# Order of the ScalarE steps in the feed-forward stage that also finishes the last batch's transposed rows

A Trainium2 kernel in raw Bass, reviewed for correctness before it was run.

## The reference

~~~python
import numpy as np
import jax
import jax.numpy as jnp
def _softmax(x, axis=-1):
    return jax.nn.softmax(x, axis=axis)
def _gelu(x):
    return jax.nn.gelu(x, approximate=True)
def _silu(x):
    return jax.nn.silu(x)
def _sigmoid(x):
    return jax.nn.sigmoid(x)
def _layernorm(x, axis=-1, eps=1e-05):
    m = jnp.mean(x, axis=axis, keepdims=True)
    v = jnp.var(x, axis=axis, keepdims=True)
    return (x - m) / jnp.sqrt(v + eps)
def _scatter_add(tgt, idx, src, axis=0):
    return tgt.at[idx].add(src)
def _segment_sum(src, seg, n):
    return jax.ops.segment_sum(src, seg, n)
kernel_name = 'mk_lm_tower_d1_tok_ids1024_r4_bb5fb0'
def setup_inputs(seed: int=0):
    np.random.seed(seed)
    _w = jnp.asarray
    def _rec_inputs():
        import jax
        import jax.numpy as jnp
        _rk = jax.random.key(seed)
        x = jax.random.randint(jax.random.fold_in(_rk, 1), (8, 512), 0, 200, jnp.int32)
        return x
    x = _rec_inputs()
    def _L0_tok_setup():
        import jax, jax.numpy as jnp
        import numpy as np
        NUM_LEVELS = 32
        SCALE = 0.15
        OPEN_TOKENS = jnp.array([40, 91, 123], dtype=jnp.int32)
        CLOSE_TOKENS = jnp.array([41, 93, 125], dtype=jnp.int32)
        def _compute_levels(token_ids, num_levels):
            is_open = (token_ids[..., None] == OPEN_TOKENS).any(-1)
            is_close = (token_ids[..., None] == CLOSE_TOKENS).any(-1)
            delta = is_open.astype(jnp.int32) - is_close.astype(jnp.int32)
            def step(lvl, d):
                lvl = jnp.clip(lvl + d, 0, num_levels - 1)
                return (lvl, lvl)
            init = jnp.zeros(token_ids.shape[0], dtype=jnp.int32)
            _, levels = jax.lax.scan(step, init, delta.T)
            return levels.T
        key = jax.random.key(seed)
        k1, k2 = jax.random.split(key)
        token_ids = jax.random.randint(k1, (8, 2048), 0, 200, dtype=jnp.int32)
        level_emb = jax.random.normal(k2, (NUM_LEVELS, 256), dtype=jnp.float32)
        return {'token_ids': token_ids, 'level_emb': level_emb}
    _L0_tok_all = _L0_tok_setup()
    _L0_tok_in = {k: v for k, v in _L0_tok_all.items() if k in ('level_emb',)}
    del _L0_tok_all
    def _L0_attn_setup():
        import jax, jax.numpy as jnp
        import numpy as np
        N_EMBD = 256
        N_HEAD = 16
        key = jax.random.key(seed)
        k1, k2, k3 = jax.random.split(key, 3)
        B, T, C = (4, 512, N_EMBD)
        x = jax.random.normal(k1, (B, T, C), dtype=jnp.float32)
        w_attn = jax.random.normal(k2, (C, 3 * C), dtype=jnp.float32) * C ** (-0.5)
        w_proj = jax.random.normal(k3, (C, C), dtype=jnp.float32) * C ** (-0.5)
        return {'x': x, 'w_attn': w_attn, 'w_proj': w_proj}
    _L0_attn_all = _L0_attn_setup()
    _L0_attn_in = {k: v for k, v in _L0_attn_all.items() if k in ('w_attn', 'w_proj')}
    del _L0_attn_all
    def _L0_ffn_setup():
        import jax, jax.numpy as jnp
        import numpy as np
        B, S, D_MODEL, D_HIDDEN = (4, 512, 256, 1024)
        def act_quant(x):
            scale = 127.0 / jnp.clip(jnp.max(jnp.abs(x), axis=-1, keepdims=True), 1e-05)
            return jnp.clip(jnp.round(x * scale), -128, 127) / scale
        def weight_quant(w):
            scale = 1.0 / jnp.clip(jnp.mean(jnp.abs(w)), 1e-05)
            return jnp.clip(jnp.round(w * scale), -1, 1) / scale
        def bit_linear(x, w):
            xq = x + jax.lax.stop_gradient(act_quant(x) - x)
            wq = w + jax.lax.stop_gradient(weight_quant(w) - w)
            return jnp.einsum('bsd,hd->bsh', xq, wq)
        def depthwise_conv1d(x_bcl, w, b):
            y = jax.lax.conv_general_dilated(x_bcl, w, window_strides=(1,), padding=[(1, 1)], dimension_numbers=('NCH', 'OIH', 'NCH'), feature_group_count=x_bcl.shape[1])
            return y + b[None, :, None]
        key = jax.random.key(seed)
        ks = jax.random.split(key, 5)
        lim1 = 1.0 / np.sqrt(D_MODEL)
        lim2 = 1.0 / np.sqrt(D_HIDDEN)
        limc = 1.0 / np.sqrt(3.0)
        return {'x': jax.random.normal(ks[0], (B, S, D_MODEL), dtype=jnp.float32), 'w1': jax.random.uniform(ks[1], (D_HIDDEN, D_MODEL), jnp.float32, -lim1, lim1), 'conv_w': jax.random.uniform(ks[2], (D_HIDDEN, 1, 3), jnp.float32, -limc, limc), 'conv_b': jax.random.uniform(ks[3], (D_HIDDEN,), jnp.float32, -limc, limc), 'w2': jax.random.uniform(ks[4], (D_MODEL, D_HIDDEN), jnp.float32, -lim2, lim2)}
    _L0_ffn_all = _L0_ffn_setup()
    _L0_ffn_in = {k: v for k, v in _L0_ffn_all.items() if k in ('w1', 'conv_w', 'conv_b', 'w2')}
    del _L0_ffn_all
    return {'x': x, 'L0_tok_level_emb': _L0_tok_in['level_emb'], 'L0_attn_w_attn': _L0_attn_in['w_attn'], 'L0_attn_w_proj': _L0_attn_in['w_proj'], 'L0_ffn_w1': _L0_ffn_in['w1'], 'L0_ffn_conv_w': _L0_ffn_in['conv_w'], 'L0_ffn_conv_b': _L0_ffn_in['conv_b'], 'L0_ffn_w2': _L0_ffn_in['w2']}
def reference(x, L0_tok_level_emb, L0_attn_w_attn, L0_attn_w_proj, L0_ffn_w1, L0_ffn_conv_w, L0_ffn_conv_b, L0_ffn_w2):
    import jax
    import jax.numpy as jnp
    def _L0_tok_ref(token_ids, level_emb):
        import jax, jax.numpy as jnp
        import numpy as np
        NUM_LEVELS = 32
        SCALE = 0.15
        OPEN_TOKENS = jnp.array([40, 91, 123], dtype=jnp.int32)
        CLOSE_TOKENS = jnp.array([41, 93, 125], dtype=jnp.int32)
        def _compute_levels(token_ids, num_levels):
            is_open = (token_ids[..., None] == OPEN_TOKENS).any(-1)
            is_close = (token_ids[..., None] == CLOSE_TOKENS).any(-1)
            delta = is_open.astype(jnp.int32) - is_close.astype(jnp.int32)
            def step(lvl, d):
                lvl = jnp.clip(lvl + d, 0, num_levels - 1)
                return (lvl, lvl)
            init = jnp.zeros(token_ids.shape[0], dtype=jnp.int32)
            _, levels = jax.lax.scan(step, init, delta.T)
            return levels.T
        levels = _compute_levels(token_ids, NUM_LEVELS)
        hierarchy_pos = level_emb[levels]
        return hierarchy_pos * SCALE
    def _L0_attn_ref(x, w_attn, w_proj):
        import jax, jax.numpy as jnp
        import numpy as np
        N_EMBD = 256
        N_HEAD = 16
        B, T, C = x.shape
        H = N_HEAD
        hs = C // H
        qkv = x @ w_attn
        q, k, v = jnp.split(qkv, 3, axis=-1)
        q = q.reshape(B, T, H, hs).transpose(0, 2, 1, 3)
        k = k.reshape(B, T, H, hs).transpose(0, 2, 1, 3)
        v = v.reshape(B, T, H, hs).transpose(0, 2, 1, 3)
        wei = jnp.einsum('bhqd,bhkd->bhqk', q, k) * hs ** (-0.5)
        causal = jnp.tril(jnp.ones((T, T), dtype=bool))
        wei = jnp.where(causal[None, None], wei, -jnp.inf)
        wei = jax.nn.softmax(wei, axis=-1)
        y = jnp.einsum('bhqk,bhkd->bhqd', wei, v)
        y = y.transpose(0, 2, 1, 3).reshape(B, T, C)
        return y @ w_proj
    def _L0_ffn_ref(x, w1, conv_w, conv_b, w2):
        import jax, jax.numpy as jnp
        import numpy as np
        B, S, D_MODEL, D_HIDDEN = (4, 512, 256, 1024)
        def act_quant(x):
            scale = 127.0 / jnp.clip(jnp.max(jnp.abs(x), axis=-1, keepdims=True), 1e-05)
            return jnp.clip(jnp.round(x * scale), -128, 127) / scale
        def weight_quant(w):
            scale = 1.0 / jnp.clip(jnp.mean(jnp.abs(w)), 1e-05)
            return jnp.clip(jnp.round(w * scale), -1, 1) / scale
        def bit_linear(x, w):
            xq = x + jax.lax.stop_gradient(act_quant(x) - x)
            wq = w + jax.lax.stop_gradient(weight_quant(w) - w)
            return jnp.einsum('bsd,hd->bsh', xq, wq)
        def depthwise_conv1d(x_bcl, w, b):
            y = jax.lax.conv_general_dilated(x_bcl, w, window_strides=(1,), padding=[(1, 1)], dimension_numbers=('NCH', 'OIH', 'NCH'), feature_group_count=x_bcl.shape[1])
            return y + b[None, :, None]
        h = bit_linear(x, w1)
        h = depthwise_conv1d(h.transpose(0, 2, 1), conv_w, conv_b)
        h = h.transpose(0, 2, 1)
        h = jax.nn.silu(h)
        return bit_linear(h, w2)
    h = _L0_tok_ref(x, L0_tok_level_emb)
    h = h + _L0_attn_ref(_layernorm(h, axis=-1), L0_attn_w_attn, L0_attn_w_proj)
    h = h + _L0_ffn_ref(_layernorm(h, axis=-1), L0_ffn_w1, L0_ffn_conv_w, L0_ffn_conv_b, L0_ffn_w2)
    return h
_drawn_inputs = setup_inputs
def setup_inputs(seed=0):
    import zlib
    import numpy as np
    out = dict(_drawn_inputs(seed))
    spreads = {}
    factors = {}
    for name, (base, spread) in spreads.items():
        noise = np.random.default_rng([zlib.crc32(name.encode()), seed]).standard_normal(out[name].shape)
        drawn = base * np.exp(spread * noise) if base else spread * noise
        out[name] = jnp.asarray(drawn.astype(out[name].dtype))
    for name, factor in factors.items():
        out[name] = (out[name] * factor).astype(out[name].dtype)
    return out
~~~

## The kernel before

This version deadlocked:

~~~text
DeadlockException: Deadlock detected!
simulate(): machine quiescent with 6 timeline(s) still parked — deadlock:
  core 0 I-1006: parked on SemWait { wait: SyncWait { sync_type: semaphore, id: 185, ant_name: Some("xt_ready"), wait_mode: sem_ge_imm, wait_value: Some(16), wait_reg: None }, receive_overhead_ns: 12 }
  core 0 I-2047: parked on SemWait { wait: SyncWait { sync_type: semaphore, id: 186, ant_name: Some("p_psum"), wait_mode: sem_ge_imm, wait_value: Some(25), wait_reg: None }, receive_overhead_ns: 4 }
  core 0 I-3434: parked on SemWait { wait: SyncWait { sync_type: semaphore, id: 187, ant_name: Some("tap_mid"), wait_mode: sem_ge_reg, wait_value: None, wait_reg: Some("DVE_tmp_3431") }, receive_overhead_ns: 7 }
  core 0 I-3721: parked on SemWait { wait: SyncWait { sync_type: semaphore, id: 200, ant_name: Some("out_ready"), wait_mode: sem_ge_reg, wait_value: None, wait_reg: Some("SP_tmp_68") }, receive_overhead_ns: 0 }
  core 0 I-3805: parked on SemWait { wait: SyncWait { sync_type: semaphore, id: 110, ant_name: Some("side_ready"), wait_mode: sem_ge_reg, wait_value: None, wait_reg: Some("Pool_tmp_2584") }, receive_overhead_ns: 8 }
  core 0 I-3834: parked on DeviceAcquire { device: Engine { engine: DVE, component: WAIT_STAGE }, role: OTHER, parts: DeviceParts { mask: 65535, mode: 0 } }
  Core 0: ACT waits for PE, PE waits for ACT.
  The program has branches, so an instruction said to be still to come may never run.
[cut]
~~~

Parts that the change does not touch are left out, as marked.

~~~python
from contextlib import ExitStack
import concourse.bass as bass
from concourse import mybir
ALU = mybir.AluOpType
ACT = mybir.ActivationFunctionType
AX_X = mybir.AxisListType.X
F32 = mybir.dt.float32
BF16 = mybir.dt.bfloat16
F16 = mybir.dt.float16
I32 = mybir.dt.int32
P = 128
B, T = 8, 512
D = 256
H, HD = 16, 16
L = 32
HID = 1024
TT = T // P
DC = D // P
HC = HID // P
QH = P // L
SC = H // QH
SIDE = (1, 2, 3)
EMB_SCALE = 0.15
LN_EPS = 1e-5
QMAX = 127.0
CLIP = 1e-5
ROUND = 12582912.0
LIFT = 256.0
FAR = -(2.0 ** 100)
FINITE = 3.0e38
OPEN = (40.0, 91.0, 123.0)
CLOSE = (41.0, 93.0, 125.0)
KB = len(OPEN + CLOSE) * B
C_ID, C_LEV, C_HEAD8, C_HEAD4, C_SUB1, C_SUB2 = 0, P, P + 1, P + 9, P + 13, P + 14
C_TOKEN, C_SIGN = P + 15, P + 16
C_ALL = P + 24
# ... lines 37 to 65 left out
def build(nc, x, level_emb, w_attn, w_proj, w1, conv_w, conv_b, w2, cf, ck, out):
    with ExitStack() as ctx:
        def sb(name, shape, dt):
            return ctx.enter_context(nc.sbuf_tensor(name, shape, dt))
        def sem(name):
            return ctx.enter_context(nc.semaphore(name))
        bank = [ctx.enter_context(nc.psum_tensor(f"bank{n}", [P, 512], F32)) for n in range(8)]
# ... lines 73 to 384 left out
                    if live[2]:
                        expand(i + 2, c)
                if rows_left:
                    turn_x(B - 1, 0)
                    turn_x(B - 1, 1)
                    pe.wait_ge(s["xt_ready"], 2 * B)
                for t in range(TT):
                    contract(i, par, t)
                for c in range(2):
                    if live[3]:
                        expand(i + 3, c)
            for half in range(2):
                for t in (2 * half, 2 * half + 1):
                    gather_values(B - 2, 0, t)
                for c in (2 * half, 2 * half + 1):
                    score_cols(B - 1, c)
            for u in range(2):
                turn_y(B - 2, 0, u)
            for u in range(2):
                turn_x(B - 4, u)
            pe.wait_ge(s["wq_ready"], 2)
            pe.wait_ge(s["exp_ready"], SC * B)
            pe.wait_ge(s["row_max_ready"], TT * B)
            for c in range(4):
                expand(0, c)
            for u in range(2):
                project(B - 2, u)
            for t in range(TT):
                gather_values(B - 1, 1, t)
            expand(0, 4)
            expand(0, 5)
            for u in range(2):
                turn_y(B - 1, 1, u)
            for u in range(2):
                turn_x(B - 3, u)
            expand(0, 6)
            expand(0, 7)
            for u in range(2):
                project(B - 1, u)
            expand(1, 0)
            expand(1, 1)
            for c in range(2, 6):
                expand(1, c)
            for u in range(2):
                turn_x(B - 2, u)
            pe.wait_ge(s["yt_ready"], 2 * B)
            turn_top(0)
            spread_scale(0, 0)
            expand(1, 6)
            expand(1, 7)
            expand(2, 0)
            expand(2, 1)
            feed(0, 0, rows_left=True)
            with pe.Fori(1, B - 4, 2) as i:
                for k in range(2):
                    feed(i + k, 1 - k)
            feed(B - 3, 1)
            feed(B - 2, 0)
            contract_last()
        @block.scalar
        def _(act):
            act.wait_ge(s["ck_in"], 32)
            nc.scalar.activation(tab_rows[3 * L:P, :], r1[3 * L:P, :], ACT.Copy).then_inc(s["low_ready"], 1)
            nc.scalar.activation(head_rows[:, :], r2[0:2 * H, :], ACT.Copy).then_inc(s["low_ready"], 1)
            act.wait_ge(s["xhat_tp"], 1)
            nc.scalar.activation(xhat_t[:, :, :].rearrange("p c l -> p (c l)"), bank[7][:, 0:D],
                                 ACT.Copy).then_inc(s["xhat_ready"], 1)
            act.wait_ge(s["qk_psum"], 1)
            nc.scalar.activation(q_t[:, :, :].rearrange("p c l -> p (c l)"), bank[0][:, 0:D],
                                 ACT.Copy, scale=float(HD) ** -0.5).then_inc(s["q_ready"], 1)
            act.wait_ge(s["w1_in"], 16)
            nc.scalar.activation(w1t[:, :, :].rearrange("p c d -> p (c d)"), w1_raw,
                                 ACT.Abs, accum_out=wsum[:, 0:1]).then_inc(s["wabs"], 1)
            act.wait_ge(s["w2_in"], 16)
            nc.scalar.activation(w2t[:, :, :].rearrange("p c d -> p (c d)"), w2_raw,
                                 ACT.Abs, accum_out=wsum[:, 1:2]).then_inc(s["wabs"], 1)
            def put_max(b):
                act.wait_ge(s["neg_psum"], b + 1)
                nc.scalar.activation(neg_t[:, :], bank[2][0:2 * H, 0:T // 2].bitcast(BF16),
                                     ACT.Copy).then_inc(s["neg_ready"], 1)
            def exponent(b, r, c):
                act.wait_ge(s["score_cols"], SC * b + c + 1)
                nc.scalar.activation(expo[r][:, c, :], bank[2 + (c + 1) % 2][:, :], ACT.Exp).then_inc(s["exp_ready"], 1)
            def put_yt(b, u):
                act.wait_ge(s["yt_psum"], 2 * b + u + 1)
                nc.scalar.activation(y_t[:, u, :, :, :].rearrange("p t c k -> p (t c k)"), bank[4 + u][:, :],
                                     ACT.Copy).then_inc(s["yt_ready"], 1)
            def put_h1(b, u):
                act.wait_ge(s["h1_psum"], 2 * b + u + 1)
                nc.scalar.activation(at(h1, b, slice(2 * u, 2 * u + 2), slice(None)),
                                     bank[6 + u][:, :].rearrange("p (t d) -> p t d", d=D), ACT.Copy).then_inc(s["h1_ready"], 1)
            def layer_norm(b, t):
                if t == 0:
                    act.wait_ge(s["rstd_ready"], 2 * b + 2)
                    act.sem_inc(s["rows_gate"], 1)
                nc.scalar.activation(xn[:, t, :], at(h1, b, t, slice(None)), ACT.Identity, bias=st[:, 6, t:t + 1],
                                     scale=st[:, 5, t:t + 1]).then_inc(s["xn_ready"], 1)
            def round_up(b, t):
                act.wait_ge(s["qs_chain"], 4 * b + 4)
                wait(act, s["x_hi_ready"], TT * b)
                nc.scalar.activation(xr[:, t, :], xn[:, t, :], ACT.Identity, bias=round_col[:, :],
                                     scale=st[:, 11, t:t + 1]).then_inc(s["xr_ready"], 1)
            def put_xt(b, u):
                act.wait_ge(s["xt_psum"], 2 * b + u + 1)
                lo, hi = 2 * u * P, (2 * u + 2) * P
                dst = (xs_t[:, :, b, lo:hi] if isinstance(b, int)
                       else xs_t[:, :, bass.ds(b, 1), lo:hi].rearrange("p k o t -> p k (o t)"))
                nc.scalar.activation(dst.rearrange("p k (t m) -> p t k m", m=P),
                                     bank[6 + u][:, :].bitcast(F16).rearrange("p (t k m) -> p t k m", t=2, k=2 * DC),
                                     ACT.Copy).then_inc(s["xt_ready"], 1)
            def attend(i, par):
                live = stages(i)
                if live[2]:
                    exponent(i + 2, par, 0)
                    exponent(i + 2, par, 1)
                for t in range(TT):
                    if live[0]:
                        layer_norm(i, t)
                if live[2]:
                    exponent(i + 2, par, 2)
                    exponent(i + 2, par, 3)
                for u in range(2):
                    if live[1]:
                        put_yt(i + 1, u)
                for u in range(2):
                    if live[-1]:
                        put_xt(i - 1, u)
                for t in range(TT):
                    if live[0]:
                        round_up(i, t)
                for u in range(2):
                    if live[1]:
                        put_h1(i + 1, u)
                if live[3]:
                    put_max(i + 3)
            def round_weights(n, v):
                act.wait_ge(s["wscaled"], 2)
                nc.scalar.activation(v, v, ACT.Identity, bias=round_col[:, :],
                                     scale=winv[:, n:n + 1]).then_inc(s["w_rounded"], 1)
            attend(-3, 1)
            exponent(0, 0, 0)
            exponent(0, 0, 1)
            round_weights(0, w1_raw)
            exponent(0, 0, 2)
            exponent(0, 0, 3)
            round_weights(1, w2_raw)
            put_max(1)
            attend(-1, 1)
            attend(0, 0)
            with act.Fori(1, B - 4, 2) as i:
                for k in range(2):
                    attend(i + k, 1 - k)
            def left_tap(b, r, c):
                act.wait_ge(s["p_psum"], HC * b + c + 1)
                if c == SIDE[0]:
                    wait(act, s["side_added"], len(SIDE) * b)
                nc.scalar.activation(side[:, SIDE.index(c), 1:T], bank[c % 4][:, 0:T - 1], ACT.Copy,
                                     scale=cws[:, c, 0:1]).then_inc(s["side_ready"], 1)
            def middle_tap(b, r, c):
                act.wait_ge(s["p_psum"], HC * b + c + 1)
                if c % 2 == 0:
                    wait(act, s["silu_ready"], 4 * b + c // 2 - 1)
                nc.scalar.activation(pre[:, c % 4, :], bank[c % 4][:, :], ACT.Identity, bias=cb[:, c:c + 1],
                                     scale=cws[:, c, 1:2]).then_inc(s["tap_mid"], 1)
            def put_o(b, r, t):
                act.wait_ge(s["o_psum"], TT * b + 2 * (t // 2) + 2)
                wait(act, s["out_ready"], b)
                nc.scalar.activation(o_copy[:, t, :], bank[6 + t // 2][:, (t % 2) * D:(t % 2 + 1) * D], ACT.Copy,
                                     scale=ht[:, r, 4, t:t + 1]).then_inc(s["o_copied"], 1)
            def taps(b, r, q):
                for c in (2 * q, 2 * q + 1):
                    if c in SIDE:
                        left_tap(b, r, c)
                    middle_tap(b, r, c)
            def silu(b, r, q):
                act.wait_ge(s["tap_right"], HC * b + 2 * q + 2)
                if any(c in SIDE for c in (2 * q, 2 * q + 1)):
                    act.wait_ge(s["side_added"], len(SIDE) * b + sum(c <= 2 * q + 1 for c in SIDE))
                wait(act, s["hid_rounded"], 4 * (b - 2) + q + 1)
                k = 2 * (q % 2)
                nc.scalar.activation(hid[:, r, 2 * q:2 * q + 2, :].rearrange("p c t -> p (c t)"),
                                     pre[:, k:k + 2, :].rearrange("p c t -> p (c t)"), ACT.Silu).then_inc(s["silu_ready"], 1)
            def put_scale(b):
                act.wait_ge(s["hs_psum"], b + 1)
                wait(act, s["scaled"], 4 * b)
                nc.scalar.activation(hscale[:, :], bank[5][:, :], ACT.Copy).then_inc(s["hs_ready"], 1)
            def feed(i, par, rows_left=False):
                live = stages(i)
                if live[1]:
                    silu(i + 1, 1 - par, 3)
                if live[2]:
                    taps(i + 2, par, 1)
                    silu(i + 2, par, 0)
                    taps(i + 2, par, 2)
                if live[1]:
                    put_scale(i + 1)
                if live[2]:
                    silu(i + 2, par, 1)
                    taps(i + 2, par, 3)
                    silu(i + 2, par, 2)
                if live[3]:
                    taps(i + 3, 1 - par, 0)
                if rows_left:
                    put_xt(B - 1, 0)
                    put_xt(B - 1, 1)
                for t in range(TT):
                    put_o(i, par, t)
            exponent(B - 1, 1, 0)
            exponent(B - 1, 1, 1)
            for t in range(TT):
                layer_norm(B - 3, t)
            exponent(B - 1, 1, 2)
            exponent(B - 1, 1, 3)
            for u in range(2):
                put_yt(B - 2, u)
            for u in range(2):
                put_xt(B - 4, u)
            act.wait_ge(s["conv_ready"], 1)
            taps(0, 0, 0)
            for t in range(TT):
                round_up(B - 3, t)
            taps(0, 0, 1)
            for u in range(2):
                put_h1(B - 2, u)
            for t in range(TT):
                layer_norm(B - 2, t)
            act.wait_ge(s["y_psum"], TT * (B - 1))
            act.wait_ge(s["wq_ready"], 2)
            silu(0, 0, 0)
            taps(0, 0, 2)
            for u in range(2):
                put_yt(B - 1, u)
            silu(0, 0, 1)
            taps(0, 0, 3)
            for u in range(2):
                put_xt(B - 3, u)
            silu(0, 0, 2)
            for t in range(TT):
                round_up(B - 2, t)
            for u in range(2):
                put_h1(B - 1, u)
            silu(0, 0, 3)
            taps(1, 1, 0)
            taps(1, 1, 1)
            for t in range(TT):
                layer_norm(B - 1, t)
            act.wait_ge(s["y_psum"], TT * B)
            silu(1, 1, 0)
            taps(1, 1, 2)
            for u in range(2):
                put_xt(B - 2, u)
            put_scale(0)
            silu(1, 1, 1)
            for t in range(TT):
                round_up(B - 1, t)
            taps(1, 1, 3)
            silu(1, 1, 2)
            taps(2, 0, 0)
            feed(0, 0, rows_left=True)
            with act.Fori(1, B - 4, 2) as i:
                for k in range(2):
                    feed(i + k, 1 - k)
            feed(B - 3, 1)
            feed(B - 2, 0)
        @block.gpsimd
        def _(pool):
            nc.gpsimd.memset(ones[:, :], 1.0).then_inc(s["set_up"], 1)
            nc.gpsimd.memset(minus_half[:, :], -0.5).then_inc(s["set_up"], 1)
            nc.gpsimd.memset(round_col[:, :], ROUND).then_inc(s["set_up"], 1)
            nc.gpsimd.memset(level_rows[:, :], 0.0).then_inc(s["set_up"], 1)
            nc.gpsimd.memset(emb_tab[:, :], 0.0).then_inc(s["set_up"], 1)
            pool.wait_ge(s["set_up"], 5)
            pool.wait_ge(s["emb_stat"], 3)
            nc.gpsimd.tensor_tensor(emv[:, 3:4], emv[:, 2:3], minus_half[:, 0:1], ALU.pow).then_inc(s["emb_stat"], 1)
            def weigh(b, r, q):
                pool.wait_ge(s["exp_ready"], SC * b + 2 * q + 2)
                e = expo[r][:, 2 * q:2 * q + 2, :]
                nc.gpsimd.tensor_tensor(e, e, count[:, r:r + 1, :].broadcast_to([P, 2, T]),
                                        ALU.mult).then_inc(s["weighted"], 1)
            def root(b):
                pool.wait_ge(s["var_ready"], b + 1)
                nc.gpsimd.tensor_tensor(st[:, 5, :], st[:, 4, :], minus_half[:, :], ALU.pow).then_inc(s["rstd_ready"], 1)
                pool.wait_ge(s["rstd_ready"], 2 * b + 1)
                nc.gpsimd.tensor_tensor(st[:, 6, :], st[:, 7, :], st[:, 5, :], ALU.mult).then_inc(s["rstd_ready"], 1)
            def quantise(b):
                pool.wait_ge(s["xr_ready"], TT * b + TT)
                pool.sem_inc(s["quantise_gate"], 1)
                for t in range(TT):
                    nc.gpsimd.tensor_scalar(xq[:, t, :], xr[:, t, :], -ROUND, st[:, 10, t:t + 1],
                                            ALU.add, ALU.mult).then_inc(s["xq_ready"], 1)
                for t in range(TT):
                    nc.gpsimd.tensor_scalar(x_hi[:, t, :], xr[:, t, :], -ROUND, st[:, 10, t:t + 1],
                                            ALU.add, ALU.mult).then_inc(s["x_hi_ready"], 1)
            def low_part(b):
                pool.wait_ge(s["x_hi_ready"], TT * b + TT)
                nc.gpsimd.tensor_tensor(x_lo[:, :, :], xq[:, :, :], x_hi[:, :, :],
                                        ALU.subtract).then_inc(s["x_lo_ready"], 1)
            def attend(i, par):
                live = stages(i)
                if live[-1]:
                    quantise(i - 1)
                if live[0]:
                    root(i)
                if live[2]:
                    weigh(i + 2, par, 0)
                if live[-1]:
                    low_part(i - 1)
                if live[2]:
                    weigh(i + 2, par, 1)
            for i in range(-2, 1):
                attend(i, i % 2)
            with pool.Fori(1, B - 4, 2) as i:
                for k in range(2):
                    attend(i + k, 1 - k)
            def add_side(b, r, c):
                n = len(SIDE) * b + SIDE.index(c) + 1
                pool.wait_ge(s["side_ready"], n)
                pool.wait_ge(s["tap_right"], HC * b + c + 1)
                nc.gpsimd.tensor_tensor(pre[:, c % 4, 1:T], pre[:, c % 4, 1:T], side[:, SIDE.index(c), 1:T],
                                        ALU.add).then_inc(s["side_added"], 1)
            def scale_hidden(b, r, q):
                pool.wait_ge(s["hs_ready"], b + 1)
                v = hid[:, r, 2 * q:2 * q + 2, :]
                nc.gpsimd.tensor_tensor(v, v, hscale[:, :].unsqueeze(1).broadcast_to([P, 2, T]),
                                        ALU.mult).then_inc(s["scaled"], 1)
            def finish(b):
                pool.wait_ge(s["o_copied"], TT * b + TT)
                pool.sem_inc(s["finish_gate"], 1)
                rows = at(h1, b, slice(None), slice(None))
                nc.gpsimd.tensor_tensor(rows, rows, o_copy[:, :, :], ALU.add).then_inc(s["out_ready"], 1)
            def feed(i, par, rows_left=False):
                live = stages(i)
                for c in SIDE[:1]:
                    if live[2]:
                        add_side(i + 2, par, c)
                if live[0]:
                    scale_hidden(i, par, 3)
                if live[-1]:
                    finish(i - 1)
                for c in SIDE[1:]:
                    if live[2]:
                        add_side(i + 2, par, c)
                if rows_left:
                    quantise(B - 1)
                    low_part(B - 1)
                if live[1]:
                    for q in range(3):
                        scale_hidden(i + 1, 1 - par, q)
            attend(B - 3, 1)
            quantise(B - 3)
            root(B - 2)
            low_part(B - 3)
            for c in SIDE:
                add_side(0, 0, c)
            quantise(B - 2)
            root(B - 1)
            add_side(1, 1, SIDE[0])
            low_part(B - 2)
            for c in SIDE[1:]:
                add_side(1, 1, c)
            for q in range(3):
                scale_hidden(0, 0, q)
            feed(0, 0, rows_left=True)
            with pool.Fori(1, B - 4, 2) as i:
                for k in range(2):
                    feed(i + k, 1 - k)
            feed(B - 3, 1)
            scale_hidden(B - 2, 0, 3)
            finish(B - 3)
            scale_hidden(B - 1, 1, 2)
            scale_hidden(B - 1, 1, 3)
            finish(B - 2)
        @block.vector
        def _(dve):
            V = nc.vector
            dve.wait_ge(s["cf_in"], 16)
            V.tensor_copy(ident_h[:, :], ident).then_inc(s["ident_ready"], 1)
            V.tensor_copy(ident_bf[:, :], ident).then_inc(s["ident_ready"], 1)
            dve.wait_ge(s["emb_in"], 16)
            V.tensor_scalar(emb[:, :], emb[:, :], EMB_SCALE, None, ALU.mult).then_inc(s["emb_done"], 1)
            dve.wait_ge(s["emb_done"], 1)
            V.bn_stats(est[:, :], emb[:, :]).then_inc(s["emb_stat"], 1)
            dve.wait_ge(s["emb_stat"], 1)
            V.bn_aggr(emv[:, 0:2], est[:, :]).then_inc(s["emb_stat"], 1)
            dve.wait_ge(s["emb_stat"], 2)
            V.tensor_scalar(emv[:, 2:3], emv[:, 1:2], LN_EPS, None, ALU.add).then_inc(s["emb_stat"], 1)
            V.tensor_copy(sign_bf[:, :], sign).then_inc(s["is_token"], 1)
            dve.wait_ge(s["x_in"], 16)
            V.tensor_scalar(is_token[:, :], ids[:, :], token, None, ALU.is_equal).then_inc(s["is_token"], 1)
            dve.wait_ge(s["emb_stat"], 4)
            V.tensor_scalar(xhat[:, :], emb[:, :], emv[:, 0:1], emv[:, 3:4], ALU.subtract,
                            ALU.mult).then_inc(s["emb_xhat"], 1)
            V.memset(y_row, 0.0).then_inc(s["lev_chain"], 1)
            dve.wait_ge(s["step_psum"], 1)
            dve.wait_ge(s["lev_chain"], 1)
            V.tensor_tensor_scan(c_sum, bank[6][0:B, :], y_row, 0.0, ALU.add, ALU.add).then_inc(s["lev_chain"], 1)
            dve.wait_ge(s["lev_chain"], 2)
            V.tensor_scalar(y_low, c_sum, -1.0, None, ALU.mult).then_inc(s["lev_chain"], 1)
            V.tensor_scalar(y_high, c_sum, -1.0, float(L - 1), ALU.mult, ALU.add).then_inc(s["lev_chain"], 1)
            dve.wait_ge(s["lev_chain"], 4)
            V.tensor_tensor_scan(y_row, y_low, y_high, 0.0, ALU.max, ALU.min).then_inc(s["lev_chain"], 1)
            dve.wait_ge(s["set_up"], 5)
            dve.wait_ge(s["lev_chain"], 5)
            V.tensor_tensor(level_rows[0:B, :], y_row, c_sum, ALU.add).then_inc(s["levels_ready"], 1)
            def split(src, dst, n, ready, rows):
                V.tensor_copy(t1[:, 0:n], src).then_inc(ready, 1)
# ... lines 791 to 1017 left out
_INS = ["x", "L0_tok_level_emb", "L0_attn_w_attn", "L0_attn_w_proj", "L0_ffn_w1", "L0_ffn_conv_w", "L0_ffn_conv_b",
        "L0_ffn_w2"]
def kernel(**inputs):
# ... lines 1021 to 1040 left out
    args = [nc.dram_tensor(n, a.shape, mybir.dt.from_np(a.dtype), kind="ExternalInput").ap()
            for n, a in arrays.items()]
    out = nc.dram_tensor("out_0", (B, T, D), F32, kind="ExternalOutput").ap()
# ... lines 1044 to 1047 left out
~~~

## The change

The first feed-forward step (`feed(0, 0, rows_left=True)`) also finishes the last batch's quantised rows: they are transposed on TensorE through banks 6 and 7 and copied to `xs_t` by ScalarE. TensorE holds its output product until those copies are done, because the product uses the same two banks. The change makes ScalarE copy the rows before it takes the first convolution taps of batch `i + 3`, which matches the order in which TensorE produces the two. All other steps keep their order.

~~~diff
--- before.py
+++ after.py
@@ -581,13 +581,13 @@
                 if live[2]:
                     silu(i + 2, par, 1)
                     taps(i + 2, par, 3)
                     silu(i + 2, par, 2)
-                if live[3]:
-                    taps(i + 3, 1 - par, 0)
                 if rows_left:
                     put_xt(B - 1, 0)
                     put_xt(B - 1, 1)
+                if live[3]:
+                    taps(i + 3, 1 - par, 0)
                 for t in range(TT):
                     put_o(i, par, t)
             exponent(B - 1, 1, 0)
             exponent(B - 1, 1, 1)
~~~

## The check

The check is the build for the chip, then a run in the instruction-level simulator with its race detector on. The run must end, and the outputs must be finite and agree with the reference within bounds. The ways it can end:

A. it passes
B. a data race: two accesses to the same memory (SBUF, PSUM or DRAM) that nothing orders, a PSUM bank conflict among them
C. a semaphore race: a wait that different increments can meet, or an increment or clear that is not ordered with a wait and can change what the wait sees
D. deadlock or hang: instructions wait on each other for ever, whether the build finds the cycle, the simulator stops, or the run times out
E. NaN or inf turns up in an output or on the way
F. wrong values: finite, but they differ from the reference by more than the check allows
G. a read of memory that was never written or still holds another tile's data, or an access out of bounds
H. the build refuses the kernel: no space, an operand or instruction that the hardware rules do not allow, or a check of the builder such as low-precision accumulation
I. the chip stops the program with an error

## The review, before the run

**The old cycle.** TensorE in `feed(0, 0, rows_left=True)` runs `turn_x(B - 1, 0)`, `turn_x(B - 1, 1)`, `pe.wait_ge(s["xt_ready"], 2 * B)`, then `contract(0, ...)`, then `expand(3, 0)` and `expand(3, 1)`. ScalarE ran `taps(3, 1, 0)` first, which needs `p_psum` at 8·3+0+1 = 25, and that comes from `expand(3, 0)`. The dump shows exactly these two values, 16 and 25. `put_xt(7, u)` sat behind the taps, so `xt_ready` stopped at 14.

**The new order on ScalarE.** `put_xt(7, 0)` and `put_xt(7, 1)` need `xt_psum` at 15 and 16. Their chain is `round_up(7)` (before `feed`), then Pool `quantise(7)` at `xr_ready` 32, then `low_part(7)`, then `turn_x(7, u)`.
- Pool reaches `quantise(7)` after `add_side(2, 0, c)` for c = 1, 2, 3. These need `side_ready` 7 to 9, from `taps(2, 0, 0)` and `taps(2, 0, 1)`, which precede `put_xt`.
- None of this needs `taps(3, 1, 0)`.
- In the old dump Pool, DVE and SP are parked on register-valued waits. They had therefore left the unrolled `feed(0)` for the loop, and TensorE stood after `turn_x`. Only the ScalarE–TensorE edge was closed.

**After the copies.** `xt_ready` reaches 16 and TensorE runs `contract(0)`, then `expand(3, 0)` and `expand(3, 1)`. These reuse banks 0 and 1, last read for c = 4 and 5 of batch 2, whose taps come earlier in the same `feed`. ScalarE then meets these waits:
- `p_psum` 25 and 26, from those two expands.
- `silu_ready` 4·3+0−1 = 11, which is `silu(2, 0, 2)`, already issued.
- `side_added` 9, from Pool's three `add_side` calls for batch 2, done before `quantise(7)`.
- `put_o(0)`: `o_psum` 2 and 4 from `contract(0)`, issued before the expands.

**Does `contract(0)` need anything behind the taps?** It needs the rounded hidden data of batch 0. `silu(2, 0, 2)` had already passed `hid_rounded` 3. The fourth follows `scale_hidden(0, 0, 3)`, which Pool has done. The DVE code is hidden; if it rounded q = 3 only after its first `tap_mid` wait in the loop, a cycle would remain. Every step of the loop has the same order of `contract` before `expand(i + 3)`, so that design would lock there too. It is unlikely.

**Banks 6 and 7.** `turn_x(7, u)` writes them and `put_xt(7, u)` reads after its own count. `contract(0)` writes after `xt_ready` 16, which covers both copies, and `put_o(0)` reads after `o_psum`. The earlier reader `put_xt(6, u)` precedes `taps(1, 1, 3)` on ScalarE. `expand(2, 2)` reuses bank 2 after `middle_tap(1, 1, 6)`, so `turn_x(7)` is ordered behind it. While ScalarE reads bank 6, TensorE writes bank 7. No same-bank overlap was found.

**Other buffers.** `xs_t[:, :, 7, ...]` is a slice of its own. It is read only by `expand(7, ...)`, after the explicit TensorE wait. `pre` slots 0 and 1 and `side` keep their waits, and their order against `silu` is unchanged.

**Loops and tail.** `Fori(1, B - 4, 2)` takes i = 1 and 3, so `feed` covers 1 to 4, then 5 and 6. There `rows_left` is false, so the emitted order is unchanged. `put_o(i)` waits for `out_ready` i from `finish(i - 1)`, which Pool runs in `feed(i)` after `o_copied` 4i. `put_scale(7)` needs `scaled` 28, which batches 0 to 6 supply. Pool's tail runs `scale_hidden(B - 2, 0, 3)` and `finish(B - 3)` before their users.

**Semaphores, shapes, numerics.** `xt_ready` is incremented by ScalarE alone, 16 in all, and no count changes. The same instructions are emitted with the same operands, and the previous version already built and simulated. Values do not depend on this order.

**Least trusted.** The code after `feed(0)` on the hidden DVE and TensorE lines, which the old run never got through: the loop and the last two batches.

A 0.83, B 0.04, C 0.02, D 0.06, E 0.005, F 0.03, G 0.005, H 0.005, I 0.005

Forecast: A

## The result

The version passed the check.

## Why

**The cycle that was cut.** The old version, which deadlocked, decides this.
- In TensorE's order, `pe.wait_ge(s["xt_ready"], 2 * B)` stands after `turn_x(B - 1, 1)` and before `contract(i, par, t)` and `expand(i + 3, c)`.
- In ScalarE's old order, `taps(i + 3, 1 - par, 0)` stood before `put_xt(B - 1, 0)`.
- TensorE waited for `xt_ready` at 16. ScalarE had issued `put_xt` for batches 0 to 6, which gives 14.
- ScalarE waited for `p_psum` at 8·3 + 0 + 1 = 25. TensorE had issued all eight expands of batches 0, 1 and 2, which gives 24, and the 25th lay behind its wait.

The dump prints 16, 25 and "ACT waits for PE, PE waits for ACT". In the new order the two copies need `xt_psum` at 15 and 16. The `turn_x` calls that supply them precede TensorE's wait, so `xt_ready` reaches 16 without any expand of batch 3.

**Why the copies do not stand too early.** The rows of batch 7 need Pool's `quantise(B - 1)`, which in Pool's order follows `add_side(2, 0, c)` for c = 1, 2, 3. Those need `side_ready` 7 to 9, from `taps(2, 0, 0)` and `taps(2, 0, 1)`. ScalarE issues both before the copies. In the old run Pool was parked on a register-valued `side_ready` wait, so it was in the loop and past `quantise(7)` and `low_part(7)`.

**Why the taps still get their data.** `taps(3, 1, 0)` needs `p_psum` 25 and 26, `side_added` 9 and `silu_ready` 4·3 + 0 − 1 = 11. The first two come from expands that the released TensorE issues. The other two were supplied in the old order as well.

**Banks 6 and 7.** `put_xt` reads `bank[6 + u]`, and `put_o` reads `bank[6 + t // 2]`, which `contract` fills. The wait for all 16 `xt_ready` increments holds the product behind both copies. `put_o` then waits for `o_psum` 2 and 4.

**Slips that would break it (not run).**
- Moving only `put_xt(B - 1, 0)` ahead of the taps leaves `xt_ready` at 15 and closes the same cycle.
- Moving both copies ahead of `taps(2, 0, 1)` would hold back `side_ready` 8. Pool would not reach `quantise(7)`, and the copies would wait for rows never made.
- Dropping TensorE's wait would also cut the cycle, but nothing shown would then keep `contract(0, ...)` from writing banks 6 and 7 under the copies.

**What stays unsettled.** The bodies of `turn_x`, `contract` and `expand`, and most of the DVE code, are not printed. That the loop and the last batches hold is shown by the pass, not by a count over their lines. Whether the new order is faster than another repair was not run.

## On a chip

No chip run is shown. The Trainium skill, page "ScalarE: Activation LUTs", says that the chip evaluates `exp` as a piecewise cubic, measured up to 165 ULP off, and this kernel uses `ACT.Exp` and `ACT.Silu` ahead of a rounding to integers. How far those table errors move the quantised values on silicon is therefore open.

## The review in hindsight

The review was right. The deciding step was to find both printed wait values in the code, `xt_ready` 16 and `p_psum` 25, and then to ask whether the moved copies depend on anything behind the new place of the taps: "None of this needs `taps(3, 1, 0)`."

It also used the old dump to show how far the other engines had come, which left a single edge to cut.

One inference is too wide: "Pool, DVE and SP are parked on register-valued waits. They had therefore left the unrolled `feed(0)` for the loop". No `feed` is shown for SP, so its wait says nothing of that step. The argument stands on Pool, whose `feed` is printed and whose `side_ready` wait belongs to this stage. The DVE's `tap_mid` wait points the same way, but its own `feed` lines are not printed either.

The doubt about the fourth rounded part of batch 0 was met with likelihood ("It is unlikely"), since the DVE lines are not printed. The pass settles it. The chance kept for D fitted that gap.

## What to carry to other kernels

When two engines deadlock, write each one's program order around the two parked waits and count which increments lie behind the other's wait. The cycle here was two steps, the rows of batch 7 and the first taps of batch 3, issued in opposite orders on the two sides.

When an instruction is moved earlier to break such a cycle, follow its producers through every other engine and check that none of them needs work which now comes later. A first or last trip with an extra flag, such as `rows_left`, deserves its own count, because its order differs from the steady loop.
